# A change to a kernel

A Trainium2 kernel in raw Bass. Each change is traced through the code before it is run; then its result is given, and at the end why.

## The inputs

From the reference program:

~~~python
kernel_name = 'mk_adaln_attn_ffn_d2_seqx_r8_929da6'
~~~

The reference program's inputs, by name, type and shape:

~~~text
x: float32 [4, 256, 256]
fside_BxSxS_0: float32 [4, 256, 256]
cond_512: float32 [4, 64]
L0_cond_w: float32 [256]
L0_cond_u: float32 [256]
L0_attn_w_qkv: float32 [256, 768]
L0_attn_w_o: float32 [256, 256]
L0_attn_dw1: float32 [256, 1, 4, 128]
L0_attn_qkw: float32 [1, 4, 128, 4, 16]
L0_attn_dd_w: float32 [256, 1, 64]
L0_cond2_w: float32 [256]
L0_cond2_u: float32 [256]
L0_ffn_router_w: float32 [16, 256]
L0_ffn_w_gate: float32 [16, 256, 176]
L0_ffn_w_up: float32 [16, 256, 176]
L0_ffn_w_down: float32 [16, 176, 256]
L0_ffn_sh_gate: float32 [256, 704]
L0_ffn_sh_up: float32 [256, 704]
L0_ffn_sh_down: float32 [704, 256]
L0_ffn_sh_gate_w: float32 [256, 1]
L1_cond_w: float32 [256]
L1_cond_u: float32 [256]
L1_attn_wq: float32 [256, 256]
L1_attn_wk: float32 [256, 64]
L1_attn_wv: float32 [256, 64]
L1_attn_wo: float32 [256, 256]
L1_cond2_w: float32 [256]
L1_cond2_u: float32 [256]
L1_ffn_W1: float32 [8, 256, 512]
L1_ffn_b1: float32 [8, 512]
L1_ffn_W2: float32 [8, 512, 512]
L1_ffn_b2: float32 [8, 512]
L1_ffn_W3: float32 [8, 512, 256]
L1_ffn_b3: float32 [8, 256]
L1_ffn_Wg: float32 [256, 8]
L1_ffn_bg: float32 [8]
~~~

## The kernel

This version passes the check below. Parts that the changes do not touch are left out, as marked.

~~~python
from contextlib import ExitStack
import concourse.bass as bass
from concourse import mybir
import numpy as np
F32 = mybir.dt.float32
BF16 = mybir.dt.bfloat16
F16 = mybir.dt.float16
U32 = mybir.dt.uint32
ALU = mybir.AluOpType
ACT = mybir.ActivationFunctionType
X = mybir.AxisListType.X
P = 128
B, T, C = 4, 256, 256
NT = B * T
CT = C // P
TT = T // P
BANK = 512
N0, HD0 = 16, 16
# ... lines 19 to 33 left out
UNITS = (NT * 2 + E1 * (P - 1)) // P
PAIRS = (UNITS - E1) // 2
SINGLES = UNITS - 2 * PAIRS
TILES = PAIRS + SINGLES
SIZES = [2, 1] * 2 + [2, 1, 1] + [2, 1] * 2 + [2, 1, 1] + [2, 1]
assert SIZES.count(2) == PAIRS and SIZES.count(1) == SINGLES
UNIT0 = [sum(SIZES[:j]) for j in range(TILES + 1)]
TABLE_AT = [SIZES[:j].count(2) if n == 2 else PAIRS + SIZES[:j].count(1) for j, n in enumerate(SIZES)]
SLOTS = 2 * P
MADE = Y0N
ROW = C + 5
W1WORDS = CT * 512 + 4 * 512 + 4 * C
PIECES = 2 * E1
CHUNKS = W1WORDS // 2 // 512
CHUNKS_AT = ((0,), (1, 2), (3,), (4, 5), (6,), (7,))
TAU = NT // P
FIRST_LATE = 2 * B + 1
LATE = 4 * B - FIRST_LATE
# ... lines 52 to 59 stand in the diff
    def __init__(self, eng, own):
        self.eng, self.own, self.n = eng, own, 0
        self.last = None
    def __call__(self, ins):
        ins.then_inc(self.own, 1)
        self.n += 1
        self.last = (self.own, self.n)
    def tell(self, ins, sem, value):
        ins.then_inc(sem, 1)
        self.last = (sem, value)
    def settle(self):
        self.eng.wait_ge(*self.last)
def spread(ap, axis, n):
    shape = list(ap.shape)
    return ap.unsqueeze(axis).broadcast_to(shape[:axis] + [n] + shape[axis:])
def build(nc, d, out, slots0, made0, slots, split1, made1):
    ctx = ExitStack()
    with ctx:
# ... lines 78 to 90 left out
        ident = sb("ident", P)
# ... lines 92 to 101 left out
        at = [0]
# ... lines 103 to 115 left out
        at[0] = 0
        wqkv, dw1, qkw, ddw, wo0 = cut(CT, 3 * C), cut(CT, 512), cut(4, 64), cut(CT, 64), cut(CT, C)
        qk, v0 = cut(TT, 2, C), cut(TT, C)
        dd, mixw, sq, ms = cut(TT, 64), cut(TT, 4, 4, N0), cut(TT * 4, 2, N0), cut(TT * 4, 2)
# ... lines 120 to 126 left out
        qT, kTb = qkT[:, 0:CT], qkT[:, CT:]
        qwT, kwT = cut(2 * CT, T), cut(2 * CT, T)
        rankq, rankkT = cut(2, 384), cut(2, 384)
        diag_pre, diag_post = cut(4, TT * 2, P), cut(4, TT * 2, P)
# ... lines 131 to 136 left out
        at[0] = 0
# ... lines 138 to 149 left out
        table0_end, at[0] = at[0], table0_at
        mid0, midT0 = cut(2, I0), cut(2, 2, P)
        at[0] = max(at[0], table0_end)
        rows0_at = at[0]
        rows0 = cut(2, TAU, ROW0)
        rows0_end, at[0] = at[0], rows0_at
        x0, XT0, y0, act0 = cut(X0N, ROW0), cut(2, CT, P), cut(Y0N, C), cut(2, I0)
        at[0] = max(at[0], rows0_end)
# ... lines 158 to 160 left out
        tiles0_end, at[0] = at[0], wt0_at + 3 * W0WORDS
        shgu, shact = cut(CT, 2 * SH0), cut(2, 512)
        at[0] = max(at[0], tiles0_end)
        sum0_at = consts_at - TAU * C - TAU
        assert at[0] <= sum0_at
        at[0] = sum0_at
# ... lines 167 to 170 left out
        at[0] = consts_at
# ... lines 172 to 175 left out
        at[0] = hT_words
# ... lines 177 to 185 left out
        at[0] = 0
# ... lines 187 to 193 left out
        before, begin = cut1(2, E1 + 1), cut1(2, E1 + 1)
# ... lines 195 to 198 left out
        at[0] = hT_words
# ... lines 200 to 210 left out
        ps = ctx.enter_context(nc.psum_tensor("ps", [P, 8, BANK], F32))
        ld = {n: sem(f"loaded_{n}") for n in ("cond", "first", "x", "attn0", "moe0", "shared", "attn1", "moe1")}
        dve_own, act_own, pool_own = sem("dve_own"), sem("act_own"), sem("pool_own")
# ... lines 214 to 217 left out
        projected, evac_a, evac_d = sem("projected"), sem("evacuated_act"), sem("evacuated_dve")
        mix_ready, norm_in, norm_out = sem("mix_ready"), sem("norm_in"), sem("norm_out")
        s_ready, s_read = sem("scores_ready"), sem("scores_read")
# ... lines 221 to 224 left out
        dg_pre, dg_post = sem("diag_pre_ready"), sem("diag_post_ready")
# ... lines 226 to 250 left out
        XT_pe, XT_ready, h_split, w_picked = sem("tile_turned"), sem("XT_ready"), sem("hidden_split"), sem("slot_weights")
        out_summed = sem("out_summed")
        l_ready, l_read = sem("hidden_ready"), sem("hidden_read")
        y1_ready, y1_read = sem("y1_ready"), sem("y1_read")
        stacked, values_ready = sem("stacks_ready"), sem("values_ready")
        sig1_ready, cond1_ready = sem("sigmoid1_ready"), sem("conditioned1_ready")
        pads_ready, qkv1_pe, stack1_ready = sem("pads_ready"), sem("qkv1_ready"), sem("stacks1_ready")
        turn1_pe, turn1_read = sem("stacks1_turned"), sem("stacks1_turned_read")
        s1_pe, max1_done = sem("scores1_ready"), sem("scores1_max_done")
        turn2_pe, turn2_read = sem("maxed_queries_turned"), sem("maxed_queries_read")
        st1_pe, exp1_done, pv1_pe = sem("scores1T_ready"), sem("probs1T_ready"), sem("pv1_done")
        oraw_read, oturn_pe, onorm_done = sem("outputs1_read"), sem("outputs1_turned"), sem("outputs1_normed")
        fin1_pe, fin1_read, wo1_pe = sem("o1_turned"), sem("o1T_ready"), sem("wo1_done")
        def stored1(j):
            first_layer = (TILES0 + MADE - 1 - j % MADE) // MADE
            return 16 * (first_layer + sum(SIZES[i] for i in range(j % MADE, j + 1, MADE)))
        block = ctx.enter_context(nc.Block())
# ... lines 268 to 275 stand in the diff
            return (6 if tau < SHD_EARLY else 0) + tau // 2
        def rows_bank(q):
            return (7, 6, 4, 5)[q]
        def shared_banks(u, up=0):
            return (6, 2, 4)[u % 3] + up
        @block.sync
        def _(sp):
            def load(dst, src, s):
                sp.dma_start(dst, src).then_inc(s, 16)
            load(condv[:], d["cond"].partition_broadcast(P), ld["cond"])
            load(wu[:], d["wu"], ld["cond"])
            load(kT[:, :, 0:T], d["fT"][:, :, 0:T], ld["first"])
            load(kT[:, :, T:], d["fT"][:, :, T:], ld["x"])
            load(xT[:], d["xT"], ld["x"])
            load(ident[:], d["ident"], ld["x"])
            for dst, n in ((wqkv, "wqkv"), (dw1, "dw1"), (qkw, "qkw"), (ddw, "ddw"), (wo0, "wo0")):
                load(dst, d[n], ld["attn0"])
# ... lines 293 to 301 left out
            for e in range(E1 + 2):
                sp.dma_start(slots[e * REGION:(e + 1) * REGION].rearrange("(a r) c -> r a c", r=P),
                             spread(d["blank"], 1, REGION // P)).then_inc(slots_blank, 16)
            for e in range(E0 + 1):
                sp.dma_start(slots0[e * REGION:(e + 1) * REGION].rearrange("(a r) c -> r a c", r=P),
                             spread(d["blank0"], 1, REGION // P)).then_inc(blank0, 16)
# ... lines 308 to 417 left out
        def _(pool):
# ... lines 419 to 434 left out
            for b in range(B):
                pool.wait_ge(norm_in, b + 1)
                pool.tensor_tensor(ms, ms, spread(small[:, 40:42], 1, TT * 4), ALU.pow).then_inc(norm_out, 1)
# ... lines 438 to 467 left out
            for stage, taus in enumerate((range(HEAD), range(HEAD, HEAD + TT), range(HEAD + TT, TAU))):
# ... lines 469 to 483 left out
        def _(act):
# ... lines 485 to 500 left out
                act.activation(sig[:], xT[:, :, bass.ds(b * T, T)], ACT.Tanh, scale=0.5).then_inc(sig_ready, 1)
            act.wait_ge(ld["x"], 48)
            def outputs_turned(b):
                act.wait_ge(tail_pe, b * TAIL0 + 8)
                act.activation(oT.rearrange("p a t -> p (a t)"), ps[:, 3], ACT.Copy).then_inc(tail_act, 1)
            sigmoid_batch(0)
            act.wait_ge(c_dve, 8)
            act.activation(ek[:, :, T:], ek[:, :, T:], ACT.Exp).then_inc(c_act, 1)
            for b in range(B):
                for h in range(2):
                    act.wait_ge(projected, b * PROJ0 + 1 + h)
                    act.activation(hid[:, 2 * h:2 * h + 2].rearrange("p c t -> p (c t)"), ps[:, 6 + h],
                                   ACT.Gelu_apprx_tanh).then_inc(evac_a, 1)
                if b:
                    outputs_turned(b - 1)
                for tt in range(TT):
                    act.wait_ge(projected, b * PROJ0 + 4 + 3 * tt)
                    act.activation(v0[:, tt], ps[:, 1 + 2 * tt, 0:C], ACT.Copy).then_inc(evac_a, 1)
# ... lines 519 to 525 stand in the diff
                act.activation(rankq[:, 1], ps[:, 3, 0:384], ACT.Copy).then_inc(evac_a, 1)
                act.wait_ge(projected, b * PROJ0 + 21)
                act.activation(rankkT[:, 1], ps[:, 5, 0:384], ACT.Copy).then_inc(evac_a, 1)
                def exps(n):
                    s = n % 2
                    act.wait_ge(lmax, b * N0 + n + 1)
                    if n >= 2:
                        act.wait_ge(r_ready, b * N0 + n - 1)
                    if n >= 3:
                        act.wait_ge(h_done, b * N0 + n - 2)
                        act.wait_ge(t_ready, b * N0 + n - 2)
                    act.activation(prob[:, n % 3, 0:P], logit[:, s, 0:P], ACT.Exp, bias=nmax[:, s, 0:1], scale=-1.0,
                                   accum_out=rsum[:, s, 0:1])
                    act.activation(prob[:, n % 3, P:], logit[:, s, P:], ACT.Exp, bias=nmax[:, s, 1:2], scale=-1.0,
                                   accum_out=rsum[:, s, 1:2]).then_inc(p_exp, 1)
                def second_rank(n):
                    if n >= 2:
                        act.wait_ge(lmax, b * N0 + n - 1)
                    for tt, cols in enumerate((slice(0, P), slice(P, 384))):
                        ins = act.activation(second[:, n % 2, cols], rankq[:, 1, cols], ACT.Copy,
                                             scale=mixw[:, tt, 0, 3, n:n + 1])
                    ins.then_inc(second_ready, 1)
                def normalise(n):
                    act.wait_ge(r_ready, b * N0 + n + 1)
                    for tt, cols in enumerate((slice(0, P), slice(P, 384))):
                        ins = act.activation(prob[:, n % 3, cols], prob[:, n % 3, cols], ACT.Copy,
                                             scale=rinv[:, n % 2, tt:tt + 1])
                    ins.then_inc(p_norm, 1)
                def turn_out(n):
                    act.wait_ge(t_ready, b * N0 + n + 1)
                    if n >= 2:
                        act.wait_ge(pv_done, b * N0 + n - 1)
                    act.activation(probT[:, n % 2], ps[:, 2 + n % 2, 0:384], ACT.Copy).then_inc(t_read, 1)
                def diagonals_post(n):
                    if n >= 4:
                        act.wait_ge(pv_done, b * N0 + n - 3)
                    for tt in range(TT):
                        for i in range(2):
                            ins = act.activation(diag_post[:, n % 4, 2 * tt + i], ident[:], ACT.Copy,
# ... lines 565 to 571 stand in the diff
                    pair = (2 * p, 2 * p + 1)
                    if p:
                        turn_out(2 * p - 2)
                        turn_out(2 * p - 1)
                        diagonals_post(2 * p - 1)
                    for n in pair:
                        if n < N0:
                            exps(n)
                    for n in pair:
                        if n + 2 < N0:
                            second_rank(n + 2)
                    for n in pair:
                        if n < N0:
                            normalise(n)
                            if n % 2 == 0:
                                diagonals_post(n)
                    if p == 1:
                        exp_slice(2 * b + 1)
# ... lines 590 to 593 left out
                for i in range(2):
                    act.wait_ge(tail_pe, b * TAIL0 + 3 + i)
# ... lines 596 to 777 left out
        def _(dve):
# ... lines 779 to 781 left out
            cs(dve.tensor_reduce(small[:, 0:4], condv[:], X, ALU.add))
# ... lines 783 to 791 left out
            cs(dve.tensor_tensor(dec[:], spread(small[:, 24:32], 2, B), spread(small[:, 8:12], 1, 4 * CT), ALU.mult))
# ... lines 793 to 798 left out
            def slice_steps(n, nth, early=False, first=False):
# ... lines 800 to 810 left out
                def forward(out, src):
                    for c in range(CT):
                        st(dve.tensor_tensor_scan(out[:, c], rate(c, T), src[:, c, cols], 0.0, ALU.mult, ALU.add))
                def backward(back, src):
                    for c in range(CT):
                        last = (b + 1) * T - 1
                        st(dve.tensor_tensor_scan(back[:, c, T - 2::-1], src[:, c, last:last + 1 - T:-1], rate(c, T - 1),
                                                  0.0, ALU.add, ALU.mult))
                    done["scan"] = st.last
                def early_own_term():
# ... lines 821 to 824 left out
                    done["own"] = st.last
                def early_sums():
                    dve.wait_ge(*done["own"])
# ... lines 828 to 880 left out
            for step in slice_steps(0, 0, first=True):
                step()
# ... lines 883 to 889 left out
            st(dve.tensor_tensor(ekv[:, :, T:], ek[:, :, T:], kT[:, :, T:], ALU.mult))
            split = []
            def residual_first(b):
                dve.wait_ge(tail_pe, b * TAIL0 + 9)
                here = xT[:, :, b * T:(b + 1) * T]
                st.tell(dve.tensor_tensor(here, here, ps[:, 7].rearrange("p (m t) -> p m t", m=CT), ALU.add),
                        x_done, b + 1)
            def condition_rows(which, cols, act_done, done):
                dve.wait_ge(route_act, act_done)
                st.tell(dve.scalar_tensor_tensor(hT[:, :, cols], hT[:, :, cols], 1.0, fac[:, which, :, cols], ALU.add, ALU.mult),
                        h_ready, done)
            own_terms = [(i, c, cols) for i, cols in ((2, slice(T, NT)), (3, slice(0, NT))) for c in range(CT)]
            def own_term_bounded(n):
                i, c, cols = own_terms[n]
                return dve.tensor_scalar(fac[:, i, c, cols], kT[:, c, cols], wu[:, 1, i, c:c + 1], 30.0, ALU.add, ALU.min)
            for b in range(B):
                def scaled_qk(tt, event):
# ... lines 907 to 937 stand in the diff
                st.settle()
                for tt in range(TT):
                    q, k = heads(qk[:, tt, 0]), heads(qk[:, tt, 1])
                    st(dve.tensor_tensor(qw[:, tt].rearrange("p i (n h) -> p i n h", h=HD0), spread(q, 1, 2),
                                         spread(mixw[:, tt, 0, 0:2], 3, HD0), ALU.mult))
# ... lines 943 to 951 stand in the diff
                    st(dve.tensor_tensor(vs[:, tt, :, 1], v, spread(dd[:, tt, 48:64], 2, HD0), ALU.mult))
                    ins = dve.tensor_tensor(vk[:, tt].rearrange("p i (n h) -> p i n h", h=HD0), spread(v, 1, 2),
                                            spread(mixw[:, tt, 3, 2:4], 3, HD0), ALU.mult)
                    if tt:
                        st.tell(ins, values_ready, b + 1)
# ... lines 957 to 969 stand in the diff
                    dve.wait_ge(s_ready, b * N0 + n + 1)
                    dve.wait_ge(second_ready, b * N0 + n + 1)
                    if n >= 2:
                        dve.wait_ge(p_exp, b * N0 + n - 1)
                    for tt in range(TT):
                        ins = dve.scalar_tensor_tensor(logit[:, s, tiles[tt]], rankq[:, 0, tiles[tt]],
                                                       mixw[:, tt, 0, 2, n:n + 1], ps[:, s, tiles[tt]],
                                                       ALU.mult, ALU.add)
                    st.tell(ins, s_read, b * N0 + n + 1)
                def maximum(n):
                    s = n % 2
                    for tt in range(TT):
                        ins = dve.tensor_tensor_reduce(logit[:, s, tiles[tt]], logit[:, s, tiles[tt]],
# ... lines 983 to 994 stand in the diff
                        dve.wait_ge(h_done, b * N0 + n)
                    for i in range(2):
                        for tt in range(TT):
                            w = mixw[:, tt, 2, i, n:n + 1]
                            dst = mixq[:, i, tiles[tt]]
                            if n == 0:
                                ins = dve.tensor_scalar(dst, prob[:, n % 3, tiles[tt]], w, None, ALU.mult)
                            else:
                                ins = dve.scalar_tensor_tensor(dst, prob[:, n % 3, tiles[tt]], w, dst, ALU.mult, ALU.add)
                    st.tell(ins, h_done, b * N0 + n + 1)
                def invert(n):
# ... lines 1006 to 1017 stand in the diff
                        if p and 2 * p + 2 < N0:
                            diagonals_pre(2 * p + 2)
                        dve.wait_ge(s_read, b * N0 + 2 * p + 1)
                        first_rank(2 * p + 1)
                        maximum(2 * p)
                        dve.wait_ge(s_read, b * N0 + 2 * p + 2)
                    if p == N0 // 2:
                        for step in own[9:12]:
                            step()
                        if b + 1 < B:
                            condition_batch(b + 1, 0, b + 2)
                    if p:
                        mix(2 * p - 2)
                    else:
                        diagonals_pre(2)
                    if p < N0 // 2:
                        maximum(2 * p + 1)
# ... lines 1035 to 1037 left out
                    else:
                        diagonals_pre(3)
                    if p < N0 // 2:
                        invert(2 * p + 1)
                    if p and 2 * p + 3 < N0:
                        diagonals_pre(2 * p + 3)
                    for step in extra.get(p, []):
                        step()
                for i in range(2):
                    dve.wait_ge(tail_pe, b * TAIL0 + 1 + i)
                    st.tell(dve.tensor_copy(mixqT[:, i], ps[:, i, 0:384]), tail_dve, b * 3 + 1 + i)
                split = slice_steps(2 * b + 2, 2 * b + 2)
                for step in split[0:4]:
                    step()
                dve.wait_ge(tail_pe, b * TAIL0 + 6)
                made = [ps[:, 4 + tt].rearrange("p (n e h) -> p e n h", e=2, h=HD0) for tt in range(TT)]
                for tt in range(TT):
                    st(dve.scalar_tensor_tensor(heads(o_tok[:, tt]), spread(dd[:, tt, 32:48], 2, HD0), 1.0,
                                                made[tt][:, 0], ALU.add, ALU.mult))
                for i in range(2):
                    for tt in range(TT):
                        st(dve.tensor_tensor(heads(o_tmp[:, tt]), heads(ps[:, tt, i * C:(i + 1) * C]),
                                             spread(mixw[:, tt, 2, 2 + i], 2, HD0), ALU.mult))
# ... lines 1061 to 1067 left out
                dve.wait_ge(tail_pe, b * TAIL0 + 7)
# ... lines 1069 to 1076 left out
                for step in split[4:6]:
                    step()
            own_term_bounded(0)
            own_term_bounded(1)
            residual_first(B - 1)
            own_term_bounded(2)
            def below_maximum(lg, pr, mx, told):
                n = pr.shape[2]
                st(dve.tensor_reduce(mx, lg[:, :, 0:n], X, ALU.max))
                st.settle()
                st.tell(dve.tensor_tensor(pr, lg[:, :, 0:n], spread(mx, 2, n), ALU.subtract), route_dve, told)
            def shares(pr, mx, act_done):
                dve.wait_ge(route_act, act_done)
                st(dve.tensor_reduce(mx, pr, X, ALU.add))
# ... lines 1091 to 1093 left out
                st(dve.tensor_tensor(pr, pr, spread(mx, 2, pr.shape[2]), ALU.mult))
# ... lines 1095 to 1118 left out
            st(dve.tensor_reduce(mx0, top0[:, :, 0:K0], X, ALU.add))
# ... lines 1120 to 1124 left out
            st(dve.tensor_tensor(top0, top0, spread(mx0, 2, 8), ALU.mult))
# ... lines 1126 to 1129 left out
            for k in range(K0):
                st(dve.tensor_tensor(oh0[:, k], spread(iota[:], 1, TAU), spread(idf0[:, :, k], 2, E0), ALU.is_equal))
            st.settle()
            st(dve.tensor_reduce(sel0.rearrange("p a e -> p (a e)"), oh0.rearrange("p k a e -> p (a e) k"), X, ALU.add))
# ... lines 1134 to 1140 left out
            st(dve.tensor_tensor(place0, ranks, spread(iota_rows0[:], 1, TAU), ALU.add))
# ... lines 1142 to 1147 left out
            st(dve.tensor_reduce(slotf0.rearrange("p k a -> p (k a)"), placed0.rearrange("p k a e -> p (k a) e"), X,
# ... lines 1149 to 1167 left out
            st(dve.tensor_tensor(passed0, spread(ends0, 1, TILES0), spread(iota_tiles0[:], 2, E0), ALU.is_le))
            st.settle()
            st(dve.tensor_reduce(tile_e0, passed0, X, ALU.add))
            st(dve.tensor_tensor(mine0, passed0, spread(ends0, 1, TILES0), ALU.mult))
            st.settle()
            st(dve.tensor_reduce(tile_at0, mine0, X, ALU.max))
# ... lines 1174 to 1184 left out
            for u in range(2, SHUNITS):
                shared_mid(u)
                if u >= 6:
                    split[u]()
# ... lines 1189 to 1205 left out
            late = [step for n in range(FIRST_LATE, 4 * B) for step in slice_steps(n, n, early=True)]
            middle(0)
            for j in range(TILES0):
# ... lines 1209 to 1212 left out
                for step in late[j * len(late) // TILES0:(j + 1) * len(late) // TILES0]:
                    step()
# ... lines 1215 to 1231 left out
            def rotate(b):
# ... lines 1233 to 1238 left out
                c, s = spread(cosk, 2, 40), spread(sink, 2, 40)
# ... lines 1240 to 1271 left out
            def maxima(i, k):
# ... lines 1273 to 1279 left out
                dve.tensor_reduce(out, ps[:, at:at + 2].rearrange("p j (r s) -> p j r s", r=nr), X, ALU.max,
                                  negate=True).then_inc(max1_done, 1)
            def normalise(i):
# ... lines 1283 to 1288 left out
                for tt in range(TT):
# ... lines 1290 to 1292 left out
                    ins = dve.tensor_tensor(dst, o, spread(scale, 3, HD1), ALU.mult)
# ... lines 1294 to 1307 left out
            def logits1(part, bank, done, told):
                dve.wait_ge(route_pe, done)
                n = part.stop - part.start
                st(dve.tensor_tensor(lg1[:, part], ps[:, bank].rearrange("p (a n) -> p a n", n=64)[:, part, 0:E1],
                                     spread(bg1, 1, n), ALU.add))
                st.settle()
                below_maximum(lg1[:, part], pr1[:, part], mx1[:, part], told)
            def choose1(part):
                n = part.stop - part.start
                choose(pr1, top1, idf1, range(part.start, part.stop))
                for k in range(2):
                    st(dve.tensor_tensor(oh1[:, k, part], spread(iota1, 1, n), spread(idf1[:, part, k], 2, E1), ALU.is_equal))
# ... lines 1320 to 1330 left out
            def combine(part, told):
                n = part.stop - part.start
                for k in range(2):
                    st(dve.tensor_tensor(placed[:, k, part], oh1[:, k, part], spread(top1[:, part, k], 2, E1), ALU.mult))
# ... lines 1335 to 1345 left out
            def place_rows(part, done, told):
# ... lines 1347 to 1349 left out
                st(dve.tensor_tensor(place[:, part], ranks, spread(iota_rows[:, 0:E1], 1, n), ALU.add))
# ... lines 1351 to 1355 left out
                for k in range(2):
                    st(dve.tensor_reduce(slotf[:, k, part], placed[:, k, part], X, ALU.add))
# ... lines 1358 to 1437 left out
            st(dve.tensor_tensor(begun, spread(count, 2, TAU), spread(full_units, 1, E1), ALU.is_ge))
            st.settle()
            st(dve.tensor_reduce(pairs_of, begun[:, :, 1::2], X, ALU.add))
            st(dve.tensor_reduce(need, begun, X, ALU.add))
# ... lines 1442 to 1456 left out
            for kind, which in kinds:
                n = which.stop - which.start
                st(dve.tensor_tensor(passed[:, which], spread(before[:, kind], 1, n), spread(iota_tiles[:, which], 2, E1 + 1),
                                     ALU.is_le))
            st.settle()
            for kind, which in kinds:
                st(dve.tensor_tensor(mine[:, which], passed[:, which], spread(begin[:, kind], 1, which.stop - which.start),
                                     ALU.mult))
            st(dve.tensor_reduce(tile_e, passed[:, :, 1:], X, ALU.add))
            st.settle()
            st(dve.tensor_reduce(tile_at, mine, X, ALU.max))
# ... lines 1468 to 1474 left out
            def pick(j):
# ... lines 1476 to 1480 left out
                st(dve.scalar_tensor_tensor(picked[:, 0:n], spread(rows[:, 0:n, C + 4], 2, 2), tile_e[:, t:t + 1],
# ... lines 1482 to 1507 left out
        def _(pe):
            def mm(o, l, r, start=True, stop=True, shared=False):
                return pe.matmul(o, l, r, start=start, stop=stop, skip_group_check=shared)
            pe.wait_ge(ld["x"], 48)
            pe.wait_ge(ld["attn0"], 128)
            def hidden0(b):
                if b == 0:
                    for k in range(CT):
# ... lines 1516 to 1519 left out
                        for c in range(4):
                            ins = mm(ps[:, 6 + c // 2, (c % 2) * T:(c % 2 + 1) * T], dw1[:, k, c * P:(c + 1) * P],
                                     xc[:, k], k + c % 2 == 0, k == CT - 1, True)
                            if k and c % 2:
                                ins.then_inc(projected, 1)
# ... lines 1525 to 1527 left out
                for c in range(4):
# ... lines 1529 to 1531 left out
                    if c % 2:
                        ins.then_inc(projected, 1)
            def tokens0(b, tt):
                tok = slice(tt * P, (tt + 1) * P)
                for o, w in ((ps[:, 2 * tt], wqkv[:, :, 0:2 * C]), (ps[:, 2 * tt + 1, 0:C], wqkv[:, :, 2 * C:]),
                             (ps[:, 2 * tt + 1, C:C + 64], ddw)):
                    for k in range(CT):
                        ins = mm(o, xc[:, k, tok], w[:, k], k == 0, k == CT - 1)
                    if w is not ddw and w.shape[2] == C:
                        continue
                    ins.then_inc(projected, 1)
            def mixing0(b):
                pe.wait_ge(evac_a, b * EVA0 + 2)
                for t2 in range(TT):
                    for c in range(4):
                        ins = mm(ps[:, 6, t2 * 256 + c * 64:t2 * 256 + (c + 1) * 64],
                                 hid[:, c, t2 * P:(t2 + 1) * P], qkw[:, c])
                ins.then_inc(projected, 1)
            for b in range(B):
                if b == 0:
                    hidden0(b)
                    tokens0(b, 0)
                mixing0(b)
                tokens0(b, 1)
                for u in range(10):
                    tt, kind = TURNS[u]
# ... lines 1558 to 1588 stand in the diff
                        pe.wait_ge(s_read, b * N0 + 2 * p)
                    for tt, cols in enumerate((slice(0, P), slice(P, 384))):
                        for n in pair:
                            rows, g = slice(32 * (n % 4), 32 * (n % 4) + 32), n // 4
                            mm(ps[:, n % 2, cols], qsT[rows, g, tt * P:(tt + 1) * P], ksT[rows, g, 0:(tt + 1) * P],
                               tt == 0, False, True)
# ... lines 1595 to 1600 stand in the diff
                        for blk, (tt, s) in enumerate(CAUSAL):
                            for i in range(2):
                                ins = mm(ps[:, n % 2, blk * P:(blk + 1) * P], rankkT[:, i, blk * P:(blk + 1) * P],
                                         diag_pre[:, n % 4, 2 * s + i], False, blk == 2 and i == 1, True)
                        ins.then_inc(s_ready, 1)
                def turn(n):
                    pe.wait_ge(p_norm, b * N0 + n + 1)
                    if n >= 2:
                        pe.wait_ge(t_read, b * N0 + n - 1)
                    for blk in range(3):
                        ins = pe.transpose(ps[:, 2 + n % 2, blk * P:(blk + 1) * P],
                                           prob[:, n % 3, blk * P:(blk + 1) * P], ident[:])
                    ins.then_inc(t_ready, 1)
                def values(p):
                    pair = (2 * p, 2 * p + 1)
                    pe.wait_ge(t_read, b * N0 + 2 * p + 2)
                    if p == 0:
                        pe.wait_ge(values_ready, b + 1)
                    vals = vs.rearrange("p t n e h -> p t n (e h)")
                    for s in range(TT):
                        for n in pair:
                            at = n // 4 % 2 * T
                            o = ps[32 * (n % 4):32 * (n % 4) + 32, 4 + n // 8, at + s * P:at + T]
                            mm(o, vals[:, s, n], probT[:, n % 2, 2 * s * P:(2 + s) * P], s == 0, s == 1, True)
                    for n in pair:
                        pe.wait_ge(dg_post, b * N0 + n + 1)
                        pT = probT[:, n % 2]
                        d0 = diag_post[:, n % 4, 0:2].rearrange("p i j -> p (i j)")
                        d1 = diag_post[:, n % 4, 2:4].rearrange("p i j -> p (i j)")
                        last = n == N0 - 1
# ... lines 1631 to 1637 stand in the diff
                    if p:
                        turn(2 * p - 2)
                        turn(2 * p - 1)
                    if p + 1 < N0 // 2:
                        scores(p + 1)
                    if p:
                        values(p - 1)
                pe.wait_ge(h_done, b * N0 + N0)
                pe.wait_ge(s_read, b * N0 + N0)
                for i in range(2):
                    for blk in range(3):
                        ins = pe.transpose(ps[:, i, blk * P:(blk + 1) * P], mixq[:, i, blk * P:(blk + 1) * P], ident[:])
                    ins.then_inc(tail_pe, 1)
                pe.wait_ge(tail_act, b * 6 + 2)
                for i in range(2):
                    for blk in range(3):
                        src = (0, 256, 512)[blk] + i * P
                        ins = pe.transpose(ps[:, 2 + i, blk * P:(blk + 1) * P], mixk[:, src:src + P], ident[:])
                    ins.then_inc(tail_pe, 1)
                pe.wait_ge(tail_act, b * 6 + 3)
                for tt in range(TT):
                    for g in range(4):
                        pe.transpose(ps[:, 4 + tt, g * P:(g + 1) * P], owT[:, g, tt * P:(tt + 1) * P], ident[:])
# ... lines 1661 to 1669 left out
                for tt in range(TT):
                    terms = [(i, s) for i in range(2) for s in range(tt + 1)]
                    for j, (i, s) in enumerate(terms):
# ... lines 1673 to 1679 left out
                for k in range(CT):
                    for tt in range(TT):
                        ins = pe.transpose(ps[:, 3, (k * TT + tt) * P:(k * TT + tt + 1) * P],
                                           o_tok[:, tt, k * P:(k + 1) * P], ident[:])
                ins.then_inc(tail_pe, 1)
                if b + 1 < B:
                    tokens0(b + 1, 0)
                    pe.wait_ge(evac_a, (b + 1) * EVA0 + 2)
# ... lines 1688 to 1702 left out
            for q in range(TAU // 2):
                for half in range(2):
                    for k in range(CT):
                        tau = 2 * q + half
                        ins = pe.transpose(ps[:, 2 + q, half * C + k * P:half * C + (k + 1) * P],
                                           hT[:, k, tau * P:(tau + 1) * P], ident[:])
# ... lines 1709 to 1742 left out
            def turn_tile0(j):
# ... lines 1744 to 1746 left out
                for k in range(CT):
                    ins = pe.transpose(ps[:, j % 2, k * P:(k + 1) * P], x0[:, j % X0N, k * P:(k + 1) * P], ident[:])
# ... lines 1749 to 1758 left out
            def turn_mid(j):
# ... lines 1760 to 1762 left out
                for k in range(2):
                    ins = pe.transpose(ps[0:HALF0, 4 + j % 2, k * P:(k + 1) * P],
                                       mid0[:, j % 2, k * HALF0:(k + 1) * HALF0], ident[:])
# ... lines 1766 to 1791 left out
            def results_turned(b):
# ... lines 1793 to 1796 left out
                for m in range(CT):
                    for half in range(TT):
                        tau = 2 * b + half
                        terms = (results0(tau % G0N)[:, 0], results0(tau % G0N)[:, 1], sum0[:, tau])
                        for n, term in enumerate(terms):
                            ins = mm(ps[:, 4 + b % 2, m * T + half * P:m * T + (half + 1) * P],
                                     term[:, m * P:(m + 1) * P], ident[:], m + half + n == 0, n == 2, True)
# ... lines 1804 to 1829 left out
            def scores(i, k):
                b, half = divmod(i, 2)
                jp, kind = divmod(k, 3)
                if i:
                    pe.wait_ge(max1_done, 6 * i + k)
                elif k >= 2:
                    pe.wait_ge(max1_done, k - 1)
                if k == 0:
                    pe.wait_ge(turn1_read, i + 1)
                    if i:
                        pe.wait_ge(turn2_read, i)
                tt, r0, nr, n = (0, 0, REP, P) if kind == 0 else (1, 2 * (kind - 1), 2, T)
                for j in range(2):
                    o = ps[:, scores_bank(i, k) + j].rearrange("p (r s) -> p r s", r=nr)[:, :, n - P:n]
                    mm(o, identb[:], spread(causal[:], 1, nr), True, False, True)
                for r in range(nr):
                    for j in range(2):
                        at32 = 32 * (2 * jp + j)
                        rows = slice(at32, at32 + 24)
                        ins = mm(ps[:, scores_bank(i, k) + j, r * n:(r + 1) * n], qT1[rows, b % 2, half, r0 + r, tt * P:(tt + 1) * P],
                                 kT1[rows, b % 2, half, 0:n], False, r == nr - 1, True)
                ins.then_inc(s1_pe, 1)
# ... lines 1852 to 1861 left out
            def scoresT(i, k):
# ... lines 1863 to 1869 left out
                for j in range(2):
                    o = ps[:, 2 + j].rearrange("p (r t) -> p r t", r=nr)[:, :, 0:P]
                    mm(o, causal[:], spread(identb[:], 1, nr), True, False, True)
# ... lines 1873 to 1895 left out
            def turn_outputs(i):
# ... lines 1897 to 1903 left out
                for tt in range(TT):
                    for r in range(REP):
                        ins = pe.transpose(ps[:, 6 + tt, r * P:(r + 1) * P],
                                           oraw[:, i % 2, r // 2, (r % 2) * T + tt * P:(r % 2) * T + (tt + 1) * P],
                                           ident[:])
                ins.then_inc(oturn_pe, 1)
            def turn_o(b):
                pe.wait_ge(onorm_done, 2 * b + 2)
                for k in range(CT):
                    for tt in range(TT):
                        ins = pe.transpose(ps[:, 6, (k * TT + tt) * P:(k * TT + tt + 1) * P],
                                           otok1[:, b % 2, tt, k * P:(k + 1) * P], ident[:])
# ... lines 1916 to 1923 left out
            def turn_rows(q):
                for half in range(2):
                    for k in range(CT):
                        tau = 2 * q + half
                        ins = pe.transpose(ps[:, rows_bank(q), half * C + k * P:half * C + (k + 1) * P],
                                           hT[:, k, tau * P:(tau + 1) * P], ident[:])
# ... lines 1930 to 1945 left out
            for k in range(6):
                scores(0, k)
            turn_maxed(0)
            for i in range(2 * B):
                b, half = divmod(i, 2)
                more = i + 1 < 2 * B
                for k in range(6):
                    scoresT(i, k)
                    if more:
                        scores(i + 1, k)
# ... lines 1956 to 1980 left out
            def turn_combination(n):
                pe.wait_ge(comb_ready, 2 * n + 1)
                for tau in range(n * HEAD, (n + 1) * HEAD):
                    ins = pe.transpose(ps[0:E1, 5 + n, tau % HEAD * P:(tau % HEAD + 1) * P], comb1[:, tau],
                                       ident[:])
                ins.then_inc(combT_pe, 1)
            def base_rows(q):
                for half in range(2):
                    tok = slice(2 * q + half, NT, TAU)
                    for k in range(CT):
                        mm(ps[:, 2 + q, half * C + k * P:half * C + (k + 1) * P], xT[:, k, tok], ident[:],
# ... lines 1992 to 2035 left out
            def layer(j, n, src, nk, c):
                slots_in = slice(0, SIZES[j] * P)
                for m in range(4):
                    if c + m >= 4:
                        pe.wait_ge(l_read, c + m - 3)
                    for k in range(nk):
                        for a, b in ((0, 0), (0, 1), (1, 0)):
                            ins = mm(ps[:, m, slots_in], weights(j, a, n, k, slice(m * P, (m + 1) * P)), src[:, b, k, slots_in],
# ... lines 2044 to 2081 left out
def kernel(**inp):
# ... lines 2083 to 2109 left out
    arrays = {
        "xT": tiles(a["x"].reshape(NT, C).T), "fT": tiles(a["fside_BxSxS_0"].reshape(NT, C).T),
        "cond": a["cond_512"], "wu": np.ascontiguousarray(np.stack([column(w), column(u)], 1)),
        "ident": np.eye(P, dtype=f4), "identb": np.eye(P).astype(ml_dtypes.bfloat16),
# ... lines 2114 to 2150 left out
~~~

## The check

Each version is built for the chip and then run in the instruction-level simulator with its race detector on. The run must end, and the outputs must be finite and agree with the reference within bounds. A version can fail by a data race, a semaphore race, a deadlock, NaN or inf, wrong values, a read of memory that it has not written, or a refusal by the build. The simulator fills memory that was never written with NaN and refuses most reads of bytes that still belong to an earlier tile.

## Change 1, to the kernel above

~~~diff
--- before.py
+++ after.py
@@ -52,8 +52,9 @@
 DONE0 = (B - 1) * T
 HEAD = TAU // 2
 EARLY = FIRST_LATE + 1
-PROJ0, EVA0, EVD0, TAIL0 = 21, 13, 10, 9
+PROJ0, EVA0, EVD0, TAIL0 = 21, 16, 7, 9
 TURNS = [(0, 0), (0, 1), (0, 4), (1, 0), (1, 1), (1, 4), (0, 2), (0, 3), (1, 2), (1, 3)]
+TURNED_ACT, TURNED_DVE = (0, 1, 2, 3, 4, 5, 6, 8), (7, 9)
 CAUSAL = [(0, 0), (1, 0), (1, 1)]
 MASKED = -1.0e30
 class Steps:
@@ -268,8 +269,10 @@
         def turned(u):
             tt, kind = TURNS[u]
             return (qsT, ksT, qwT, kwT, qkT)[kind][:, :, tt * P:(tt + 1) * P]
+        def turned_at(u):
+            return {8: 2, 9: 4}.get(u, u)
         def turned_bank(u):
-            return ps[:, u % 8].rearrange("p (g t) -> p g t", g=4)
+            return ps[:, turned_at(u)].rearrange("p (g t) -> p g t", g=4)
         def scores_bank(i, k):
             return 2 * (k % 2) if i == 0 else 0
         def shared_down_bank(tau):
@@ -519,7 +522,7 @@
                     act.activation(dd[:, tt], ps[:, 1 + 2 * tt, C:C + 64], ACT.Tanh).then_inc(evac_a, 1)
                 if b == 0:
                     sigmoid_batch(1)
-                for u in range(0, 10, 2):
+                for u in TURNED_ACT:
                     act.wait_ge(projected, b * PROJ0 + 8 + u)
                     act.activation(turned(u), turned_bank(u), ACT.Copy).then_inc(evac_a, 1)
                 act.wait_ge(projected, b * PROJ0 + 19)
@@ -565,7 +568,7 @@
                                                  scale=mixw[:, tt, 3, i, n:n + 1])
                     ins.then_inc(dg_post, 1)
                 act.wait_ge(mix_ready, b + 1)
-                act.wait_ge(evac_a, b * EVA0 + 12)
+                act.wait_ge(evac_a, b * EVA0 + 15)
                 second_rank(0)
                 second_rank(1)
                 for p in range(N0 // 2 + 1):
@@ -907,31 +910,34 @@
                     dve.wait_ge(projected, b * PROJ0 + 3 + 3 * tt)
                     st(dve.tensor_scalar(qk[:, tt, 0], ps[:, 2 * tt, 0:C], HD0 ** -0.5, None, ALU.mult))
                     st.tell(dve.tensor_copy(qk[:, tt, 1], ps[:, 2 * tt, C:]), evac_d, b * EVD0 + event)
-                scaled_qk(0, 1)
-                if b:
-                    residual_first(b - 1)
-                dve.wait_ge(projected, b * PROJ0 + 5)
-                flat = mixw.rearrange("p t c i m -> p (t c) i m")
-                st.tell(dve.tensor_copy(mixw.rearrange("p t c i m -> p (t c i m)"), ps[:, 6]), evac_d, b * EVD0 + 2)
-                st.settle()
-                st(dve.tensor_tensor(sq, flat[:, :, 0:2], flat[:, :, 0:2], ALU.mult))
-                st.settle()
-                st(dve.tensor_reduce(ms, sq, X, ALU.add))
-                st.settle()
-                st.tell(dve.tensor_scalar(ms, ms, 1.0 / N0, 1e-6, ALU.mult, ALU.add), norm_in, b + 1)
-                scaled_qk(1, 3)
-                st.settle()
-                dve.wait_ge(evac_a, b * EVA0 + 6)
                 def heads(ap):
                     return ap.rearrange("p (n h) -> p n h", h=HD0)
-                for tt in range(TT):
+                def stack_heads(tt):
                     q, k = heads(qk[:, tt, 0]), heads(qk[:, tt, 1])
+                    dve.wait_ge(evac_a, b * EVA0 + 4 + 2 * tt)
                     st(dve.scalar_tensor_tensor(qs[:, tt, :, 0], spread(dd[:, tt, 0:16], 2, HD0), 1.0, q,
                                                 ALU.add, ALU.mult))
                     st(dve.tensor_copy(qs[:, tt, :, 1], q))
                     st(dve.tensor_copy(ks[:, tt, :, 0], k))
                     st.tell(dve.tensor_tensor(ks[:, tt, :, 1], k, spread(dd[:, tt, 16:32], 2, HD0), ALU.mult),
                             stacked, b * 4 + tt + 1)
+                scaled_qk(0, 1)
+                st.settle()
+                stack_heads(0)
+                if b:
+                    residual_first(b - 1)
+                dve.wait_ge(projected, b * PROJ0 + 5)
+                flat = mixw.rearrange("p t c i m -> p (t c) i m")
+                st.tell(dve.tensor_copy(mixw.rearrange("p t c i m -> p (t c i m)"), ps[:, 6]), evac_d, b * EVD0 + 2)
+                st.settle()
+                st(dve.tensor_tensor(sq, flat[:, :, 0:2], flat[:, :, 0:2], ALU.mult))
+                st.settle()
+                st(dve.tensor_reduce(ms, sq, X, ALU.add))
+                st.settle()
+                st.tell(dve.tensor_scalar(ms, ms, 1.0 / N0, 1e-6, ALU.mult, ALU.add), norm_in, b + 1)
+                scaled_qk(1, 3)
+                st.settle()
+                stack_heads(1)
                 dve.wait_ge(norm_out, b + 1)
                 st.tell(dve.tensor_tensor(flat[:, :, 0:2], flat[:, :, 0:2], spread(ms, 3, N0), ALU.mult),
                         mix_ready, b + 1)
@@ -943,9 +949,9 @@
                     st.tell(dve.tensor_tensor(kw[:, tt].rearrange("p i (n h) -> p i n h", h=HD0), spread(k, 1, 2),
                                               spread(mixw[:, tt, 1, 0:2], 3, HD0), ALU.mult),
                             stacked, b * 4 + tt + 3)
-                for u in range(1, 10, 2):
+                for at, u in enumerate(TURNED_DVE):
                     dve.wait_ge(projected, b * PROJ0 + 8 + u)
-                    st.tell(dve.tensor_copy(turned(u), turned_bank(u)), evac_d, b * EVD0 + 4 + u // 2)
+                    st.tell(dve.tensor_copy(turned(u), turned_bank(u)), evac_d, b * EVD0 + 4 + at)
                 for tt in range(TT):
                     v = heads(v0[:, tt])
                     st(dve.tensor_copy(vs[:, tt, :, 0], v))
@@ -957,13 +963,20 @@
                     else:
                         st(ins)
                 dve.wait_ge(projected, b * PROJ0 + 18)
-                st.tell(dve.tensor_copy(rankq[:, 0], ps[:, 2, 0:384]), evac_d, b * EVD0 + 9)
-                for step in split[6:9]:
+                st.tell(dve.tensor_copy(rankq[:, 0], ps[:, 2, 0:384]), evac_d, b * EVD0 + 6)
+                def diagonals_pre(n):
+                    if n >= 4:
+                        dve.wait_ge(s_ready, b * N0 + n - 3)
+                    dve.tensor_tensor(diag_pre[:, n % 4].rearrange("p (t i) j -> p t i j", t=TT),
+                                      spread(spread(ident[:], 1, 2), 1, TT), spread(mixw[:, :, 1, 2:4, n], 3, P),
+                                      ALU.mult).then_inc(dg_pre, 1)
+                for n in range(2):
+                    diagonals_pre(n)
+                dve.wait_ge(projected, b * PROJ0 + 20)
+                st.tell(dve.tensor_copy(rankkT[:, 0], ps[:, 4, 0:384]), evac_d, b * EVD0 + 7)
+                for step in split[6:8]:
                     step()
-                dve.wait_ge(projected, b * PROJ0 + 20)
-                st.tell(dve.tensor_copy(rankkT[:, 0], ps[:, 4, 0:384]), evac_d, b * EVD0 + 10)
-                st.settle()
-                dve.wait_ge(evac_a, b * EVA0 + 12)
+                st.settle()
                 tiles = (slice(0, P), slice(P, 384))
                 def first_rank(n):
                     s = n % 2
@@ -983,12 +996,6 @@
                                                        second[:, s, tiles[tt]], -1.0, 3.0e38, ALU.add, ALU.min,
                                                        nmax[:, s, tt:tt + 1])
                     st.tell(ins, lmax, b * N0 + n + 1)
-                def diagonals_pre(n):
-                    if n >= 4:
-                        dve.wait_ge(s_ready, b * N0 + n - 3)
-                    dve.tensor_tensor(diag_pre[:, n % 4].rearrange("p (t i) j -> p t i j", t=TT),
-                                      spread(spread(ident[:], 1, 2), 1, TT), spread(mixw[:, :, 1, 2:4, n], 3, P),
-                                      ALU.mult).then_inc(dg_pre, 1)
                 def mix(n):
                     dve.wait_ge(p_norm, b * N0 + n + 1)
                     if n % 2 or n == N0 - 2:
@@ -1006,12 +1013,8 @@
                     dve.wait_ge(p_exp, b * N0 + n + 1)
                     st.tell(dve.reciprocal(rinv[:, n % 2], rsum[:, n % 2]), r_ready, b * N0 + n + 1)
                 own = slice_steps(2 * b + 1, 2 * b + 1)
-                extra = {0: split[11:12] + own[0:1], 1: own[1:2], 2: own[2:3], 3: own[3:4], 4: own[4:5], 5: own[5:6],
+                extra = {0: split[8:12] + own[0:1], 1: own[1:2], 2: own[2:3], 3: own[3:4], 4: own[4:5], 5: own[5:6],
                          7: own[6:9]}
-                for n in range(2):
-                    diagonals_pre(n)
-                for step in split[9:11]:
-                    step()
                 for p in range(N0 // 2 + 1):
                     if p < N0 // 2:
                         first_rank(2 * p)
@@ -1558,31 +1561,15 @@
                     if u in (0, 3, 6, 8):
                         pe.wait_ge(stacked, b * 4 + 1 + (0, 3, 6, 8).index(u))
                     if u == 8:
-                        pe.wait_ge(evac_a, b * EVA0 + 7)
+                        pe.wait_ge(evac_a, b * EVA0 + 9)
                     if u == 9:
-                        pe.wait_ge(evac_d, b * EVD0 + 4)
+                        pe.wait_ge(evac_a, b * EVA0 + 11)
                     src = (qs[:, tt].rearrange("p n e h -> p (n e h)"), ks[:, tt].rearrange("p n e h -> p (n e h)"),
                            qw[:, tt].rearrange("p i c -> p (i c)"), kw[:, tt].rearrange("p i c -> p (i c)"),
                            qk[:, tt].rearrange("p i c -> p (i c)"))[kind]
                     for g in range(4):
-                        ins = pe.transpose(ps[:, u % 8, g * P:(g + 1) * P], src[:, g * P:(g + 1) * P], ident[:])
+                        ins = pe.transpose(ps[:, turned_at(u), g * P:(g + 1) * P], src[:, g * P:(g + 1) * P], ident[:])
                     ins.then_inc(projected, 1)
-                pe.wait_ge(evac_a, b * EVA0 + 11)
-                pe.wait_ge(evac_d, b * EVD0 + 8)
-                for i in range(2):
-                    for tt in range(TT):
-                        for k in range(CT):
-                            ins = mm(ps[:, 2 + i, tt * P:P + tt * 2 * P], qwT[:, 2 * i + k, tt * P:(tt + 1) * P],
-                                     kTb[:, k, 0:(tt + 1) * P], k == 0, k == CT - 1)
-                    ins.then_inc(projected, 1)
-                for i in range(2):
-                    for s in range(TT):
-                        for k in range(CT):
-                            ins = mm(ps[:, 4 + i, s * 256:s * 256 + (2 - s) * P], kwT[:, 2 * i + k, s * P:(s + 1) * P],
-                                     qT[:, k, s * P:], k == 0, k == CT - 1)
-                    ins.then_inc(projected, 1)
-                pe.wait_ge(evac_a, b * EVA0 + 13)
-                pe.wait_ge(evac_d, b * EVD0 + 10)
                 def scores(p):
                     pair = (2 * p, 2 * p + 1)
                     if p:
@@ -1595,6 +1582,22 @@
                     for n in pair:
                         mm(ps[:, n % 2, 0:384].rearrange("p (a j) -> p a j", a=3)[:, 0::2], identb[:],
                            spread(causal[:], 1, 2), False, False, True)
+                pe.wait_ge(evac_a, b * EVA0 + 11)
+                scores(0)
+                pe.wait_ge(evac_a, b * EVA0 + 14)
+                for i in range(2):
+                    for tt in range(TT):
+                        for k in range(CT):
+                            ins = mm(ps[:, 2 + i, tt * P:P + tt * 2 * P], qwT[:, 2 * i + k, tt * P:(tt + 1) * P],
+                                     kTb[:, k, 0:(tt + 1) * P], k == 0, k == CT - 1)
+                    ins.then_inc(projected, 1)
+                pe.wait_ge(evac_d, b * EVD0 + 5)
+                for i in range(2):
+                    for s in range(TT):
+                        for k in range(CT):
+                            ins = mm(ps[:, 4 + i, s * 256:s * 256 + (2 - s) * P], kwT[:, 2 * i + k, s * P:(s + 1) * P],
+                                     qT[:, k, s * P:], k == 0, k == CT - 1)
+                    ins.then_inc(projected, 1)
                 def second_terms(p):
                     for n in (2 * p, 2 * p + 1):
                         pe.wait_ge(dg_pre, b * N0 + n + 1)
@@ -1631,7 +1634,8 @@
                         mm(ps[:, 6, 0:256], pT[:, 0:P], d0, n == 0, last, True)
                         mm(ps[:, 7, 0:256], pT[:, P:2 * P], d0, n == 0, last, True)
                         mm(ps[:, 7, 256:512], pT[:, 2 * P:], d1, False, last, True).then_inc(pv_done, 1)
-                scores(0)
+                pe.wait_ge(evac_a, b * EVA0 + 16)
+                pe.wait_ge(evac_d, b * EVD0 + 7)
                 for p in range(N0 // 2 + 1):
                     if p < N0 // 2:
                         second_terms(p)
~~~

### Trace

1. The hunks in order.
 - Constants: EVA0 goes 13→16, EVD0 goes 10→7, and the new TURNED_ACT/TURNED_DVE split the ten turns 8/2.
 - turned_at: u=8 goes to bank 2 and u=9 to bank 4; the other turns use bank u.
 - ACT copies turns 0–6 and 8. Its wait before second_rank(0) becomes +15.
 - DVE: stack_heads(tt) becomes a function that waits on evac_a +4+2*tt. stack_heads(0) moves ahead of residual_first, the mixw copy and scaled_qk(1,3).
 - DVE turn copies are u=7 and u=9. rankq tells 6 and rankkT tells 7. diagonals_pre and the split steps move.
 - extra[0] takes split[8:12].
 - PE: waits at u=8 and u=9 change, scores(0) moves before the rank products, and the waits are renumbered.

2. Do the evac_a counts add up?
 - Per batch: hid gives 1,2; v0/dd give 3,4 (tt=0) and 5,6 (tt=1).
 - Turns 0,1,2,3,4,5,6,8 give 7,8,9,10,11,12,13,14.
 - rankq[1] gives 15 and rankkT[1] gives 16. That equals EVA0 = 16.

3. Do the evac_d counts add up?
 - scaled_qk(0) gives 1, mixw 2, scaled_qk(1) 3.
 - Turns 7 and 9 give 4 and 5, rankq[0] gives 6, rankkT[0] gives 7. EVD0 = 7 matches.
 - projected is unchanged: 7 before the turns, then 8..17 for u=0..9, then 18..21.

4. Reused banks at the turns.
 - u=8 writes bank 2, last filled by u=2, whose copy gives evac_a 9. `pe.wait_ge(evac_a, b * EVA0 + 9)` covers it.
 - u=9 writes bank 4, filled by u=4, whose copy gives 11. The wait of 11 covers it.

5. scores(0) early.
 - It reads qsT and ksT for both tt, from turns 0,1,3,4 (evac_a 7,8,10,11).
 - It writes banks 0 and 1, whose turns gave 7 and 8. `pe.wait_ge(evac_a, b * EVA0 + 11)` closes all of these.

6. Rank products.
 - Banks 2 and 3 need turns 8 and 3 copied (14, 10). The operands qwT (turns 6, 8) and kTb (turns 2, 5) are all ≤14, and the wait is 14.
 - Banks 4 and 5 need turn 9 (evac_d 5) and turn 5 (evac_a 12). kwT needs turns 7 and 9 (evac_d 4, 5). The wait is evac_d 5, after evac_a 14, so this holds.

7. Banks at the first turns, which the moved stack_heads(0) now releases earlier. The projection layout is tokens0(b,0): q,k in bank 0 and v,dd in bank 1; tokens0(b,1): q,k in bank 2 and v,dd in bank 3. The PE turn loop has `if u in (0, 3, 6, 8): pe.wait_ge(stacked, b * 4 + 1 + ...)`, so u=0 waits for 1, u=3 for 2, u=6 for 3 and u=8 for 4. u=1 and u=2 have no wait of their own.
 - u=0, bank 0: its reader scaled_qk(0,1) finishes before stacked reaches b*4+1. Covered.
 - u=1, bank 1: its readers are v0 and dd on ACT (evac_a 3, 4). stack_heads(0) waits for evac_a +4 before stacked 1. Covered.
 - u=2, bank 2: its reader is scaled_qk(1,3), with `ps[:, 2 * tt, 0:C]` and `ps[:, 2 * tt, C:]` at tt=1. What orders that reader before the transpose?

8. DVE order after the change for b=0: scaled_qk(0,1); settle; stack_heads(0), whose last instruction posts stacked=1; then the wait on projected 5, the mixw copy, sq, ms, the norm_in tell, and only then scaled_qk(1,3), which waits for projected 6. So stacked=1 is posted five instructions ahead of the first read of bank 2.

9. PE order for b=0: mixing0 (projected 5), tokens0(0,1) writing bank 2 (projected 6) and bank 3 (projected 7), then u=0 after stacked≥1, u=1, and u=2: `pe.transpose(ps[:, turned_at(2), ...])` with turned_at(2)=2. No wait for evac_d 3 or stacked 2 stands before u=2; the first such wait is at u=3. Formerly both stack_heads ran after scaled_qk(1,3) and its settle, so stacked 1 implied that bank 2 had been read. That implication is lost.

10. Could another chain close it? The PE waits seen from mixing0 up to u=2 are evac_a +2 in mixing0 and stacked +1. evac_a 2 comes from ACT's hid copies, which know nothing of scaled_qk(1). The stacked value 1 cannot come from a later event, as the DVE posts in order. So TensorE's write of bank 2 and VectorE's read of bank 2 are unordered. They are on the same quadrants and bytes, and the Trainium skill's PSUM page says simultaneous access by two engines to one bank and quadrant is a collision. The q,k of tt=1 can also be overwritten before they are copied. The same holds at b=1..3, where residual_first lengthens the delay further.

11. u=3 writes bank 3. Its readers are v0/dd of tt=1 (evac_a 5, 6), and stack_heads(1) waits for +6 before stacked 2. Covered. u=6 writes bank 6, whose mixw copy precedes stacked 3. Covered. Bank 7 at u=7: hid was read at evac_a 2, and residual_first(b-1) reads bank 7 before stacked 3. Covered.

12. Removed DVE wait evac_a +12: first_rank reads rankq[:, 0], written by the DVE itself and settled; second is guarded by second_ready. The ACT wait of 15 matches rankq[1]. turn() writes banks 2/3 after evac_a 16 and evac_d 7, both waited for before the p loop.

13. Deadlock? stack_heads(0) needs evac_a 4, which needs projected 4 and, for b≥1, tail_pe +8 of the previous batch, posted before tokens0(b,0). scaled_qk(1) needs projected 6, posted before any turn. No cycle is seen.

14. Weighing: the counts agree, and one dependency is dropped. At b=0, u=2 the PE transpose into bank 2 is not ordered after the DVE reads in scaled_qk(1,3). This is absent on every schedule, and a race detector meets it before any output is compared. Overwritten q,k would be the later consequence. The forecast is a data race on PSUM bank 2.

Verdict before the run: it fails with a data race (chance of passing: 3 in 100).

### Result

The version failed with a data race.

~~~text
PsumBankConflict: PSUM bank conflict (core 0): DVE READ(ps) and the earlier PE WRITE(ps) both use PSUM bank 2, partitions 0-31, and nothing orders them: the earlier instruction is PE instruction #39 and engine DVE is only synchronized with PE instructions through #24.
Prior Instruction I-8982 :  PE Matmult out=[dt.float32@ps_set+1280:[[4096, 128], [1, 128]]] in=[dt.float32@ident_set:[[128, 128], [1, 128]], dt.float32@arena_set+3712:[[31200, 128], [1, 128]]] start_tensor_calc=True stop_tensor_calc=True is_transpose=True tile_size=(128, 128) tile_position=(0, 0) 
Current Instruction I-5513 : DVE TensorScalarPtr wait:S[projected]>=6 out=[dt.float32@arena_set+3968:[[31200, 128], [1, 256]]] in=[dt.float32@ps_set+1024:[[4096, 128], [1, 256]], 0.25] op0=AluOpType.mult reverse0=False op1=AluOpType.bypass reverse1=False apply_transpose=False is_tensor_scalar_addr=False is_scalar_tensor_tensor=False is_tensor_tensor_scan=False negate_second_output=False  update:S[dve_own]++1
~~~

## Trying a fix

Steps 7 to 10 already found it. PE instruction #39, writing at ps_set+1280, is the u=2 transpose into bank 2; the DVE TensorScalarPtr at ps_set+1024 with projected>=6 is the first read in scaled_qk(1, 3). PE must wait for evac_d 3.

~~~diff
--- before.py
+++ after.py
@@ -1561,4 +1561,6 @@
                     if u in (0, 3, 6, 8):
                         pe.wait_ge(stacked, b * 4 + 1 + (0, 3, 6, 8).index(u))
+                    if u == 2:
+                        pe.wait_ge(evac_d, b * EVD0 + 3)
                     if u == 8:
                         pe.wait_ge(evac_a, b * EVA0 + 9)
~~~

evac_d 3 is posted by the second bank 2 read of scaled_qk(1, 3), so both reads precede u=2. DVE needs projected 5 and 6 for it, both posted before the turns, and likely the previous batch's tail_pe 9 as well, so no cycle appears. No count changes. The remaining risk is a fault hidden behind this one, such as arena reuse in left-out lines by the earlier stack_heads(0) or the moved split steps. Chance of passing: 84 in 100.

The patched version passed the check.

The run confirms that the wait before turn 2 removes the conflict and that no second fault was hidden behind it in the simulator; the patched version was not run on a chip. The patch cures the fault. Turns 0 and 1 may still start after `stacked` 1. Turn 2, and the TensorE work queued behind it, now waits for both bank 2 reads in `scaled_qk(1, 3)`, and so also for the VectorE work queued ahead of them, such as the `mixw` copy. Waiting there for `stacked` 2 would also do, with more order. The forecast's word on the previous batch's `tail_pe` 9 rests partly on left-out lines.

## Why change 1 failed

The deciding rule, from the message and the Trainium skill's PSUM page, is that two engines' accesses to one bank and quadrant need ordering. Before the change both stacking steps followed `scaled_qk(1, 3)` and `st.settle()`, so the first `stacked` post implied that the bank had been read.

A chip is exposed too: overlap raises `PSUM_COLLISION` and spoils reads, and an earlier transpose replaces q and k. Not run on a chip.

The trace in hindsight. The forecast was right, and steps 7 to 10 decided it. The recount agrees: `evac_a` ends at 16, `evac_d` at 7, and turn copies 2, 4 and 8 post 9, 11 and 14. The patched version keeps the waits of steps 4 to 6, the removal in step 12 and the order in step 13, so under the simulator those doubts are settled. Step 10 speaks only of waits seen; the message settles that no unseen one orders the pair. Its claim for b=1..3 follows from the code but was not run without the added wait, since the check stopped at the first conflict.

To carry over. When a producer's signal is moved earlier on its engine, list every read and write that the old signal covered by program order and the new one does not. For each later conflicting access on another engine, in PSUM to the same bank and quadrant, check that some wait, its own or an earlier one on its engine, still orders it.
